# A change to a kernel

A Trainium2 kernel in Tile for eight cores. Each change is traced through the code before it is run; then its result is given, and at the end why.

## The inputs

From the reference program:

~~~python
kernel_name = 'mk_xattn_ffn_d2_seqx_r8_c8e7ea'
~~~

The reference program's inputs, by name, type and shape, before any split over the cores:

~~~text
x: bfloat16 [8, 128, 256]
ctx_2048: bfloat16 [8, 128, 256]
L0_xattn_ssm_kernel: bfloat16 [16, 256]
L0_xattn_D: bfloat16 [16]
L0_ffn_Wr: bfloat16 [256, 8]
L0_ffn_Wg: bfloat16 [8, 256, 256]
L0_ffn_Wu: bfloat16 [8, 256, 256]
L0_ffn_Wd: bfloat16 [8, 256, 256]
L1_xattn_theta_w: bfloat16 [64, 128]
L1_xattn_theta_b: bfloat16 [64]
L1_xattn_phi_w: bfloat16 [64, 128]
L1_xattn_phi_b: bfloat16 [64]
L1_xattn_g_w: bfloat16 [64, 128]
L1_xattn_g_b: bfloat16 [64]
L1_xattn_ln_gamma: bfloat16 [64, 256]
L1_xattn_ln_beta: bfloat16 [64, 256]
L1_xattn_out_w: bfloat16 [128, 64]
L1_xattn_out_b: bfloat16 [128]
L1_ffn_gate_w: bfloat16 [32, 256]
L1_ffn_w11: bfloat16 [32, 128, 256]
L1_ffn_w33: bfloat16 [32, 128, 256]
L1_ffn_w22: bfloat16 [32, 256, 128]
L1_ffn_sw1: bfloat16 [256, 256]
L1_ffn_sw2: bfloat16 [256, 256]
L1_ffn_sw3: bfloat16 [256, 256]
~~~

## The kernel

This version passes the check below.

~~~python
from concourse import mybir
import concourse.bass as bass
from concourse.kernels.custom_comms import mesh
A = mybir.ActivationFunctionType
O = mybir.AluOpType
X = mybir.AxisListType.X
BF = mybir.dt.bfloat16
HF = mybir.dt.float16
F32 = mybir.dt.float32
G = [list(range(8))]
S8 = ("core_a", "core_b", "hbm")
def input_shard_spec():
    r = {n: (S8, None, None) for n in ("x", "ctx_2048", "L1_ffn_w11", "L1_ffn_w33", "L1_ffn_w22")}
    for n in ("L1_ffn_sw1", "L1_ffn_sw3", "L1_ffn_sw2"):
        r[n] = (S8, None)
    return r
def kernel(tc, ins, outs):
    nc = tc.nc
    E = mybir.EngineType
    with tc.tile_pool(name="sb", bufs=1) as sb, tc.tile_pool(name="wk", bufs=2) as wk, tc.tile_pool(
        name="ps", bufs=2, space=bass.MemoryType.PSUM
    ) as ps, tc.tile_pool(name="acc", bufs=1, space=bass.MemoryType.PSUM) as accp, tc.tile_pool(
        name="dr", bufs=1, space=bass.MemoryType.DRAM
    ) as dr:
        wallA = sb.tile([128, 8, 4, 4, 128], BF, name="wallA")
        wallB = sb.tile([128, 8, 4, 256], BF, name="wallB")
        wallS = sb.tile([128, 8, 2, 96], BF, name="wallS")
        every = sb.tile([128, 8, 256], BF, name="every")
        with tc.collective(
            replica_groups=G, shared_outs=[wallA[:], wallB[:], wallS[:], every[:]], sems=7
        ) as co, tc.manual_schedule(engines={E.PE, E.Activation, E.Pool, E.DVE, E.SP}):
            body(tc, ins, outs, sb, wk, ps, accp, dr, wallA, wallB, wallS, every, co)
W1 = 4
W3 = (6, 2, 1, 1, 2, 2, 6, 6)
def body(tc, ins, outs, sb, wk, ps, accp, dr, wallA, wallB, wallS, every, co):
    nc = tc.nc
    V, S, P, T = nc.vector, nc.scalar, nc.gpsimd, nc.tensor
    ld = nc.sync.dma_start
    cnt = [0]
    def mtile(shape, dt, tag="m"):
        cnt[0] += 1
        return ps.tile(shape, dt, name=f"pm{cnt[0]}", tag=tag)
    def sbt(name, shape, dt):
        return sb.tile(shape, dt, name=name)
    ssm = ins["L0_xattn_ssm_kernel"]
    pad = dr.tile([2, 256], BF, name="pad")
    s_ap, p_ap = ssm[:, :], pad[:, :]
    ctx = sbt("ctx", [128, 256], BF)
    ld(ctx[:], ins["ctx_2048"][0])
    x0 = sbt("x0", [128, 256], BF)
    TT = sbt("TT", [128, 16, 256], BF)
    def loadTT(lo, hi):
        ld(TT[:, lo:hi, :], bass.AP(s_ap.tensor, s_ap.offset + lo * 256 - 127, [[1, 128], [256, hi - lo], [1, 256]]))
    loadTT(1, 4)
    ld(x0[:], ins["x"][0])
    ld(pad[:, :], ssm[0:1, :].to_broadcast([2, 256]))
    for k in (4, 8, 12):
        loadTT(k, k + 4)
    ld(TT[:, 0, :], bass.AP(p_ap.tensor, p_ap.offset + 129, [[1, 128], [1, 256]]))
    raw = {}
    for n in ("w11", "w33", "w22"):
        raw[n] = sbt("raw" + n, [128, 4 * 256], BF)
    def ownload(n):
        ld(raw[n][:].rearrange("p (e d) -> p e d", e=4), ins["L1_ffn_" + n].rearrange("e i d -> i e d"))
    ownload("w11")
    ownload("w33")
    wr = sbt("wr", [128, 2, 8], BF)
    ld(wr[:], ins["L0_ffn_Wr"].rearrange("(c p) e -> p c e", p=128))
    Wg, Wu, Wd = (sbt(n, [128, 8, 2, 256], BF) for n in ("Wg", "Wu", "Wd"))
    shst = sbt("shst", [128, 256], BF)
    thph = sbt("thph", [128, 128], BF)
    small = [(shst[k * 32 : k * 32 + 32, :], ins["L1_ffn_" + n][:, :]) for k, n in enumerate(("sw1", "sw3", "sw2", "gate_w"))]
    small += [(thph[k * 64 : k * 64 + 64, :], ins["L1_xattn_" + n][:, :]) for k, n in enumerate(("theta_w", "phi_w"))]
    gamma, beta = sbt("gamma", [128, 128], BF), sbt("beta", [128, 128], BF)
    for t, n in ((gamma, "L1_xattn_ln_gamma"), (beta, "L1_xattn_ln_beta")):
        for c in range(2):
            small.append((t[c * 64 : c * 64 + 64, :], ins[n][:, c * 128 : c * 128 + 128]))
    for half in range(2):
        for t, n in ((Wg, "L0_ffn_Wg"), (Wu, "L0_ffn_Wu"), (Wd, "L0_ffn_Wd")):
            ld(t[:, half * 4 : half * 4 + 4], ins[n][half * 4 : half * 4 + 4].rearrange("e (c p) i -> p e c i", p=128))
            for _ in range(2):
                if small:
                    ld(*small.pop(0))
    ld(
        raw["w22"][:].rearrange("p (e c i) -> p e c i", e=4, c=2),
        ins["L1_ffn_w22"].rearrange("e (c p) i -> p e c i", p=128),
    )
    ident = sbt("ident", [128, 128], BF)
    P.memset(ident[:], 1.0)
    P.affine_select(ident[:], ident[:], pattern=[[-1, 128]], compare_op=O.is_equal, fill=0.0, base=0, channel_multiplier=1)
    msk = sbt("msk", [128, 128], BF)
    P.memset(msk[:], 1.0)
    P.affine_select(msk[:], msk[:], pattern=[[1, 128]], compare_op=O.is_ge, fill=0.0, base=-127, channel_multiplier=1)
    Dc = sbt("Dc", [128, 1], BF)
    P.dma_start(Dc[:], ins["L0_xattn_D"][:].unsqueeze(1).to_broadcast([16, 8]))
    bd = sbt("bd", [128, 16, 8], BF)
    P.memset(bd[:], 1.0)
    P.affine_select(bd[:], bd[:], pattern=[[-8, 16], [0, 8]], compare_op=O.is_ge, fill=0.0, base=0, channel_multiplier=1)
    P.affine_select(bd[:], bd[:], pattern=[[8, 16], [0, 8]], compare_op=O.is_ge, fill=0.0, base=7, channel_multiplier=-1)
    mhalf = sbt("mhalf", [128, 1], F32)
    V.memset(mhalf[:], -0.5)
    fz = sbt("fz", [128, 512], BF)
    V.memset(fz[:], 0.5)
    onesr = sbt("onesr", [128, 256], BF)
    V.memset(onesr[:], 1.0)
    def warm(t, n):
        for _ in range(n):
            T.matmul(t[:], fz[:, 0:128], fz[:], start=True, stop=True, skip_group_check=True)
    onesF = sbt("onesF", [128, 128], F32)
    V.memset(onesF[:], 1.0 / 128.0)
    dmy = sbt("dmy", [128, 4], F32)
    S.activation(dmy[:, 0:1], mhalf[:], A.Silu)
    identh = sbt("identh", [128, 128], HF)
    V.tensor_copy(identh[:], ident[:])
    ident256 = sbt("ident256", [128, 128], BF)
    V.tensor_scalar(ident256[:], ident[:], 256.0, None, op0=O.mult)
    identF = sbt("identF", [128, 128], F32)
    V.tensor_copy(identF[:], ident[:])
    ident16 = sbt("ident16", [128, 128], BF)
    V.tensor_scalar(ident16[:], ident[:], 16.0, None, op0=O.mult)
    def lnstats(src, k):
        st = sbt(f"st{k}", [128, 6], F32)
        V.bn_stats(st[:], src)
        mv = sbt(f"mv{k}", [128, 2], F32)
        V.bn_aggr(mv[:], st[:])
        rs = sbt(f"rs{k}", [128, 1], F32)
        V.tensor_scalar(mv[:, 1:2], mv[:, 1:2], 1e-5, None, op0=O.add)
        P.tensor_tensor(rs[:], mv[:, 1:2], mhalf[:], op=O.pow)
        return mv, rs
    def center(src, mv, k):
        xc = sbt(f"xc{k}", [128, 256], HF)
        V.tensor_scalar(xc[:], src, mv[:, 0:1], None, op0=O.subtract)
        return xc
    def normT(xc, rs, k):
        dgr = sbt(f"dgr{k}", [128, 128], HF)
        V.tensor_scalar(dgr[:], identh[:], rs[:], None, op0=O.mult)
        d = [sbt(f"xnT{k}{c}", [128, 128], HF) for c in range(2)]
        for c in range(2):
            pt = mtile([128, 128], F32)
            T.matmul(pt[:], xc[:, c * 128 : (c + 1) * 128], dgr[:], start=True, stop=True)
            (V.tensor_copy if c == 0 else S.copy)(d[c][:], pt[:])
        return d
    def transpose2(src, name, copy):
        pt = mtile([128, 2, 128], HF)
        for c in range(2):
            T.transpose(pt[:, c, :], src[:, c * 128 : (c + 1) * 128], identh[:])
        d = sbt(name, [128, 2, 128], HF)
        copy(d[:], pt[:])
        return d
    wt = accp.tile([128, 512], F32, name="wt", tag="acc2")
    warm(wt, 3)
    crev = sbt("crev", [128, 2, 128], BF)
    V.tensor_copy(crev[:, 0, :], ctx[:, 127::-1])
    V.tensor_copy(crev[:, 1, :], ctx[:, 255:127:-1])
    ctp = mtile([128, 2, 128], F32)
    for c in range(2):
        T.matmul(ctp[:, c, :], crev[:, c, :], ident[:], start=True, stop=True)
    ctxT = sbt("ctxT", [128, 2, 128], HF)
    S.mul(ctxT[:], ctp[:], 0.25)
    q = sbt("q", [128, 256], HF)
    kv = [sbt(f"kv{c}", [128, 16, 8, 8], HF) for c in range(2)]
    def mkkv(e, c, hf):
        cc = ctxT[:, c, hf * 64 : hf * 64 + 64].rearrange("p (h i) -> p h i", i=8)
        e.tensor_tensor(
            kv[c][:, hf * 8 : hf * 8 + 8],
            cc.unsqueeze(3).to_broadcast([128, 8, 8, 8]),
            cc.unsqueeze(2).to_broadcast([128, 8, 8, 8]),
            op=O.mult,
        )
    def mask(e, k):
        lo = k * 4
        hi = k * 4 + 4
        e.tensor_tensor(
            TT[:, lo:hi, 0:128], TT[:, lo:hi, 0:128], msk[:].unsqueeze(1).to_broadcast([128, hi - lo, 128]), op=O.mult
        )
    mkkv(P, 1, 1)
    st0 = sbt("st0", [128, 6], F32)
    V.bn_stats(st0[:], x0[:])
    mkkv(V, 0, 0)
    mv0 = sbt("mv0", [128, 2], F32)
    V.bn_aggr(mv0[:], st0[:])
    V.tensor_scalar(mv0[:, 1:2], mv0[:, 1:2], 1e-5, 256.0, op0=O.add, op1=O.mult)
    rq = sbt("rq", [128, 1], F32)
    P.tensor_tensor(rq[:], mv0[:, 1:2], mhalf[:], op=O.pow)
    mkkv(V, 1, 0)
    bdD = sbt("bdD", [128, 128], BF)
    V.tensor_scalar(bdD[:], bd[:].rearrange("p a b -> p (a b)"), Dc[:], None, op0=O.mult)
    V.tensor_scalar(q[:], x0[:], mv0[:, 0:1], rq[:], op0=O.subtract, op1=O.mult)
    mkkv(P, 0, 1)
    for k in range(4):
        mask(V, k)
    wq = sbt("wq", [128, 256], HF)
    P.tensor_tensor(wq[:], ctx[:], q[:], op=O.mult)
    owz = sbt("owz", [128, 2, 128], BF)
    P.memset(owz[:], 0.0)
    gwn = sbt("gwn", [64, 128], BF)
    P.dma_start(gwn[:], ins["L1_xattn_g_w"][:, :])
    outw = sbt("outw", [128, 2, 64], BF)
    ow_ap = ins["L1_xattn_out_w"][:, :]
    P.dma_start(outw[:], bass.AP(ow_ap.tensor, ow_ap.offset, [[64, 128], [0, 2], [1, 64]]))
    sm = {}
    for n, r in (("theta_b", 64), ("phi_b", 64)):
        sm[n] = sbt(n, [r, 1], BF)
        P.dma_start(sm[n][:], ins["L1_xattn_" + n][:].unsqueeze(1))
    warm(wt, 6)
    qT = transpose2(q, "qT", S.copy)
    xr = accp.tile([128, 256], F32, name="xr", tag="acc")
    T.matmul(xr[:], ident[:], x0[:], start=True, stop=False, skip_group_check=True)
    prod = sbt("prod", [128, 2, 8, 16, 8], HF)
    for hf in range(2):
        for lc in range(2):
            yt = mtile([128, 8, 8, 8], F32, tag="g" if lc == 0 else "u")
            for h in (1, 2, 3, 4, 5, 6, 7, 0):
                hh = hf * 8 + h
                o = yt[:, h].rearrange("p i j -> p (i j)")
                r0 = kv[0][:, hh].rearrange("p i j -> p (i j)")
                r1 = kv[1][:, hh].rearrange("p i j -> p (i j)")
                if lc == 0:
                    T.matmul(o, TT[:, hh, 0:128], r0, start=True, stop=True)
                else:
                    T.matmul(o, TT[:, hh, 128:256], r0, start=True, stop=False)
                    T.matmul(o, TT[:, hh, 0:128], r1, start=False, stop=True)
            qv = qT[:, lc, hf * 64 : hf * 64 + 64].rearrange("p (h i) -> p h i", i=8)
            V.tensor_tensor(
                prod[:, lc, :, hf * 8 : hf * 8 + 8, :].rearrange("p i h j -> p h i j"),
                yt[:],
                qv.unsqueeze(3).to_broadcast([128, 8, 8, 8]),
                op=O.mult,
            )
    dps = mtile([128, 256], F32)
    T.matmul(dps[:], bdD[:], wq[:], start=True, stop=True)
    dsb = sbt("dsb", [128, 256], HF)
    S.copy(dsb[:], dps[:])
    dt_ = sbt("dt_", [128, 256], HF)
    P.tensor_tensor(dt_[:], dsb[:], ctx[:], op=O.mult)
    ownA = sbt("ownA", [128, 4, 4, 128], BF)
    ownB = sbt("ownB", [128, 4, 256], BF)
    def owntr(hf):
        pt = mtile([128, 2, 4, 128], BF)
        for k in range(2):
            for w in range(2):
                for dc in range(2):
                    o = (hf * 2 + k) * 256 + dc * 128
                    T.transpose(pt[:, k, w * 2 + dc, :], raw[("w11", "w33")[w]][:, o : o + 128], ident[:])
        S.copy(ownA[:, hf * 2 : hf * 2 + 2], pt[:])
    owntr(0)
    for lc in range(2):
        if lc == 1:
            T.matmul(xr[:], ident16[:], dt_[:], start=False, stop=False, skip_group_check=True)
        for i in range(8):
            T.matmul(
                xr[:, lc * 128 : lc * 128 + 128],
                prod[:, lc, i].rearrange("p h j -> p (h j)"),
                ident256[:],
                start=False,
                stop=(i == 7),
                skip_group_check=True,
            )
    mv1, rs1 = lnstats(xr[:], 1)
    outbr, gbr = sbt("outbr", [1, 128], BF), sbt("gbr", [1, 64], BF)
    P.dma_start(outbr[:], ins["L1_xattn_out_b"][:].unsqueeze(0))
    P.dma_start(gbr[:], ins["L1_xattn_g_b"][:].unsqueeze(0))
    xc1 = center(xr[:], mv1, 1)
    smp = mtile([128, 576], BF, tag="u")
    T.transpose(smp[:, 0:128], thph[:], ident[:])
    T.transpose(smp[:, 128:192], gwn[:], ident[:64, :64])
    T.transpose(smp[:, 192:320], outw[:].rearrange("p c l -> p (c l)"), ident[:])
    for dc in range(2):
        T.transpose(smp[:, 320 + dc * 128 : 448 + dc * 128], shst[:, dc * 128 : dc * 128 + 128], ident[:])
    smT = sbt("smT", [128, 192], BF)
    S.copy(smT[:], smp[:, 0:192])
    owntr(1)
    thp = mtile([64, 256], F32, tag="u")
    T.matmul(thp[:], smT[:, 0:64], ctx[:], start=True, stop=True)
    warm(wt, W1)
    xn1T = normT(xc1, rs1, 1)
    ownS = sbt("ownS", [128, 2, 96], BF)
    gaT = sbt("gaT", [128, 2, 32], BF)
    shv = smp[:, 320:576].rearrange("p (c f) -> p c f", c=2)
    S.copy(ownS[:], shv[:, :, 0:96])
    for c in range(2):
        S.copy(owz[c * 64 : c * 64 + 64, c, :], smp[c * 64 : c * 64 + 64, 192:320])
    theta = sbt("theta", [64, 256], HF)
    V.tensor_scalar(theta[:], thp[:], sm["theta_b"][:], None, op0=O.add)
    V.tensor_copy(gaT[:], shv[:, :, 96:128])
    def bcast(dst, src_, k, pat):
        co.remote_dma_broadcast_einops(dst, src_, remote_sem=co.sems[k], repeat=pat)
        co.wait_inc(co.sems[k], 16, acquire=[dst])
    def bcastA(k):
        bcast(wallA[:, :, 2 * k : 2 * k + 2], ownA[:, 2 * k : 2 * k + 2], k, "R p k a f -> S p R k a f")
    lp = mtile([128, 8], F32)
    for c in range(2):
        T.matmul(lp[:], xn1T[c][:], wr[:, c, :], start=(c == 0), stop=(c == 1))
    def up0(e2, mid=None):
        pts = []
        for W, tag in ((Wg, "g"), (Wu, "u")):
            pt = mtile([128, 2, 2, 128], F32, tag=tag)
            pts.append(pt)
            for e in range(2):
                for c in range(2):
                    for hc in range(2):
                        T.matmul(
                            pt[:, c, e, :],
                            W[:, e2 * 2 + e, hc, c * 128 : c * 128 + 128],
                            xn1T[hc][:],
                            start=(hc == 0),
                            stop=(hc == 1),
                        )
            if tag == "g" and mid:
                mid()
        return pts
    lg = lp
    m8 = sbt("m8", [128, 8], F32)
    V.max(m8[:], lg[:])
    nb = sbt("nb", [128, 1], F32)
    V.tensor_scalar(nb[:], m8[:, 0:1], m8[:, 1:2], -0.5, op0=O.add, op1=O.mult)
    th0 = sbt("th0", [128, 8], F32)
    S.activation(th0[:], lg[:], A.Tanh, bias=nb[:])
    sel = sbt("sel", [128, 8], F32)
    V.tensor_scalar(sel[:], lg[:], m8[:, 1:2], 0.5, op0=O.is_ge, op1=O.mult)
    c0 = sbt("c0", [128, 8], HF)
    V.scalar_tensor_tensor(c0[:], th0[:], 1.0, sel[:], op0=O.add, op1=O.mult)
    cb0 = sbt("cb0", [128, 8, 128], BF)
    fl = lambda t: t[:].rearrange("p c e t -> p c (e t)")
    def silu0(gp, up, evac):
        sg = wk.tile([128, 2, 2, 128], BF, name="sg", tag="sg")
        S.activation(sg[:], gp[:], A.Silu)
        if evac:
            us = wk.tile([128, 2, 2, 128], HF, name="us", tag="us")
            S.copy(us[:], up[:])
            up = us
        return sg, up
    def act0c(sg):
        V.tensor_scalar(sg[:], sg[:], 7.0, -7.0, op0=O.min, op1=O.max)
    def act0m(su):
        hu = wk.tile([128, 2, 2, 128], BF, name="hu", tag="hu")
        V.tensor_tensor(hu[:], su[0][:], su[1][:], op=O.mult)
        return hu
    def act0b(hu, e2, eng):
        cbv = cb0[:, e2 * 2 : e2 * 2 + 2, :].rearrange("p e t -> p (e t)").unsqueeze(1).to_broadcast([128, 2, 256])
        hc_ = sbt(f"hc_{e2}", [128, 2, 2, 128], BF)
        eng.tensor_tensor(fl(hc_), fl(hu), cbv, op=O.mult)
        return hc_
    def down0(e2, hc_):
        for e in range(2):
            for c in range(2):
                T.matmul(
                    xr[:],
                    hc_[:, c, e, :],
                    Wd[:, e2 * 2 + e, c, :],
                    start=False,
                    stop=(e2 == 3 and e == 1 and c == 1),
                    skip_group_check=True,
                )
    def cbc0(qd):
        cp = mtile([128, 4, 128], F32)
        for e in range(4):
            T.matmul(cp[:, e, :], c0[:, qd * 4 + e : qd * 4 + e + 1].to_broadcast([128, 128]), ident[:], start=True, stop=True)
        cps.append(cp)
    cps = []
    def cbe(qd):
        V.tensor_copy(cb0[:, qd * 4 : qd * 4 + 4, :], cps[qd][:])
    p0 = up0(0)
    sg0 = silu0(*p0, True)
    p1 = up0(1)
    cbc0(0)
    cbc0(1)
    sg1 = silu0(*p1, True)
    act0c(sg0[0])
    cbe(0)
    h0 = act0b(act0m(sg0), 0, V)
    p2 = up0(2)
    act0c(sg1[0])
    m1 = act0m(sg1)
    h1 = act0b(m1, 1, P)
    bcast(wallS[:], ownS[:], 3, "R p a f -> S p R a f")
    bcastA(0)
    bcastA(1)
    sg2 = silu0(*p2, True)
    p3 = up0(3)
    cbe(1)
    act0c(sg2[0])
    h2 = act0b(act0m(sg2), 2, P)
    sg3 = silu0(*p3, False)
    S.activation(dmy[:, 1:2], mhalf[:], A.Exp)
    act0c(sg3[0])
    h3 = act0b(act0m(sg3), 3, V)
    for e2, h_ in enumerate((h0, h1, h2, h3)):
        down0(e2, h_)
    mv2, rs2 = lnstats(xr[:], 2)
    xc2 = center(xr[:], mv2, 2)
    pt = mtile([128, 4, 256], BF, tag="u")
    for k in range(4):
        for c in range(2):
            o = k * 256 + c * 128
            T.transpose(pt[:, k, c * 128 : c * 128 + 128], raw["w22"][:, o : o + 128], ident[:])
    S.copy(ownB[:], pt[:])
    bcast(wallB[:], ownB[:], 2, "R p a f -> S p R a f")
    pgT = sbt("pgT", [128, 128], HF)
    V.tensor_scalar(pgT[:], smT[:, 64:192], rs2[:], None, op0=O.mult)
    wt2 = mtile([128, 512], F32)
    warm(wt2, W3[0])
    php = mtile([64, 256], F32)
    T.matmul(php[:], pgT[:, 0:64], xc2[:], start=True, stop=True)
    warm(wt2, W3[1])
    phi = sbt("phi", [64, 256], HF)
    V.tensor_scalar(phi[:], php[:], sm["phi_b"][:], None, op0=O.add)
    scp = mtile([128, 2, 256], F32, tag="g")
    for c in range(2):
        T.matmul(scp[:, c, :], theta[:, c * 128 : c * 128 + 128], phi[:], start=True, stop=True)
    gxp = mtile([128, 2, 64], F32)
    for c in range(2):
        T.matmul(gxp[:, c, :], xc2[:, c * 128 : c * 128 + 128], pgT[:, 64:128], start=True, stop=False)
        T.matmul(gxp[:, c, :], onesr[0:1, 0:128], gbr[:], start=False, stop=True)
    gx = sbt("gx", [128, 2, 65], HF)
    P.memset(gx[:, :, 64:65], 1.0)
    S.copy(gx[:, :, 0:64], gxp[:])
    stp = mtile([128, 2, 256], F32, tag="u")
    for sc in range(2):
        T.matmul(stp[:, sc, :], phi[:, sc * 128 : sc * 128 + 128], theta[:], start=(sc == 0), stop=False, skip_group_check=True)
    wt3 = accp.tile([128, 512], F32, name="wt3", tag="acc2")
    warm(wt3, W3[2])
    s13 = sbt("s13", [128, 2, 2, 256], BF)
    for wi in range(2):
        P.tensor_copy(
            s13[:, wi].rearrange("p a (r f) -> p r a f", f=32), wallS[:, :, :, wi * 32 : wi * 32 + 32]
        )
    nmx = sbt("nmx", [128, 2], BF)
    V.tensor_reduce(nmx[:], scp[:], axis=X, op=O.max, negate=True)
    pT = sbt("pT", [128, 2, 256], BF)
    for sc in range(2):
        for c in range(2):
            T.matmul(
                stp[:, sc, c * 128 : c * 128 + 128],
                nmx[:, c : c + 1].to_broadcast([128, 128]),
                ident[:],
                start=False,
                stop=True,
                skip_group_check=True,
            )
    S.activation(pT[:], stp[:], A.Exp)
    T.matmul(xr[:], ident[:], ctx[:], start=False, stop=False, skip_group_check=True)
    T.matmul(xr[:], outbr[:], onesr[0:1, :], start=False, stop=False, skip_group_check=True)
    warm(wt3, W3[3])
    ttps = []
    for c in range(2):
        ttp = mtile([128, 65], F32)
        for sc in range(2):
            T.matmul(ttp[:], pT[:, sc, c * 128 : c * 128 + 128], gx[:, sc, :], start=(sc == 0), stop=(sc == 1))
        ttps.append(ttp)
    rsm = sbt("rsm", [128, 2], F32)
    for c in (1, 0):
        V.reciprocal(rsm[:, c : c + 1], ttps[c][:, 64:65])
    tt = sbt("tt", [128, 2, 64], HF)
    S.mul(tt[:, 1, :], ttps[1][:, 0:64], rsm[:, 1:2])
    V.tensor_scalar(tt[:, 0, :], ttps[0][:, 0:64], rsm[:, 0:1], None, op0=O.mult)
    S.activation(dmy[:, 2:3], mhalf[:], A.Silu)
    warm(wt3, W3[4])
    ttf = tt[:].rearrange("p c l -> p (c l)")
    st = sbt("lst", [128, 6], F32)
    V.bn_stats(st[:], ttf)
    sq = sbt("sq", [128, 2], F32)
    V.bn_aggr(sq[:], st[:])
    V.scalar_tensor_tensor(sq[:, 1:2], sq[:, 0:1], sq[:, 0:1], sq[:, 1:2], op0=O.mult, op1=O.add)
    warm(wt3, W3[5])
    mmp = mtile([128, 2], F32)
    T.matmul(mmp[:], onesF[:], sq[:], start=True, stop=True)
    tx = mtile([128, 128], HF)
    T.transpose(tx[:], ttf, identh[:])
    warm(wt3, W3[6])
    ngm = sbt("ngm", [128, 1], F32)
    V.tensor_scalar(ngm[:], mmp[:, 0:1], -1.0, None, op0=O.mult)
    vv = sbt("vv", [128, 1], F32)
    e2 = sbt("e2", [128, 1], F32)
    V.tensor_scalar(e2[:], mmp[:, 1:2], 1e-5, None, op0=O.add)
    V.scalar_tensor_tensor(vv[:], mmp[:, 0:1], ngm[:], e2[:], op0=O.mult, op1=O.add)
    lrs = sbt("lrs", [128, 1], F32)
    P.tensor_tensor(lrs[:], vv[:], mhalf[:], op=O.pow)
    z = sbt("z", [128, 128], F32)
    V.scalar_tensor_tensor(z[:], tx[:], ngm[:], gamma[:], op0=O.add, op1=O.mult)
    z2 = sbt("z2", [128, 128], F32)
    V.scalar_tensor_tensor(z2[:], z[:], lrs[:], beta[:], op0=O.mult, op1=O.add)
    hr = sbt("hr", [128, 128], BF)
    V.tensor_scalar(hr[:], z2[:], 0.0, None, op0=O.max)
    for c in range(2):
        T.matmul(xr[:, c * 128 : c * 128 + 128], owz[:, c, :], hr[:], start=False, stop=True, skip_group_check=True)
    mv3, rs3 = lnstats(xr[:], 3)
    xc3 = center(xr[:], mv3, 3)
    warm(wt3, W3[7])
    xn3T = normT(xc3, rs3, 3)
    gtp = mtile([128, 32], F32)
    for c in range(2):
        T.matmul(gtp[:], xn3T[c][:], gaT[:, c, :], start=(c == 0), stop=(c == 1))
    gp = mtile([128, 4, 128], F32, tag="g")
    up = mtile([128, 4, 128], F32, tag="u")
    for wi, pt in ((0, gp), (1, up)):
        for e in range(2):
            for dc in range(2):
                T.matmul(
                    pt[:, e, :], s13[:, wi, dc, e * 128 : e * 128 + 128], xn3T[dc][:], start=(dc == 0), stop=(dc == 1)
                )
    th1 = sbt("th1", [128, 32], F32)
    S.activation(th1[:], gtp[:], A.Tanh, scale=0.5)
    gm = sbt("gm", [128, 8], F32)
    gv = gtp[:].rearrange("p (g k) -> p g k", k=4)
    V.tensor_reduce(gm[:], gv, axis=X, op=O.max)
    gs = sbt("gs", [128, 8], F32)
    V.max(gs[:], gm[:])
    sig = sbt("sig", [128, 32], F32)
    V.tensor_scalar(sig[:], th1[:], 0.5, 0.50000006, op0=O.mult, op1=O.add)
    pen = sbt("pen", [128, 8], F32)
    V.tensor_scalar(pen[:], gm[:], gs[:, 3:4], -1e30, op0=O.is_lt, op1=O.mult)
    ml = sbt("ml", [128, 32], F32)
    V.tensor_tensor(
        ml[:].rearrange("p (g k) -> p g k", k=4), gv, pen[:].unsqueeze(2).to_broadcast([128, 8, 4]), op=O.add
    )
    sgs = sbt("sgs", [128, 2, 128], BF)
    S.activation(sgs[:], gp[:, 0:2, :], A.Silu)
    t8 = sbt("t8", [128, 8], F32)
    V.max(t8[:], ml[:])
    ws = sbt("ws", [128, 32], BF)
    wsum = sbt("wsum", [128, 1], F32)
    rk = lambda t: t[:].rearrange("p (r k) -> p r k", k=4)
    V.scalar_tensor_tensor(
        ws[:].rearrange("p (k r) -> p r k", r=8), rk(ml), t8[:, 5:6], rk(sig), op0=O.is_ge, op1=O.mult, accum_out=wsum[:]
    )
    hsh = sbt("hsh", [128, 2, 128], BF)
    V.tensor_tensor(hsh[:], sgs[:], up[:, 0:2, :], op=O.mult)
    y1 = accp.tile([128, 256], F32, name="y1", tag="acc2")
    hh = []
    def up1(gi):
        k, r0 = gi // 2, (gi % 2) * 4
        gp = mtile([128, 4, 128], F32, tag="g")
        up = mtile([128, 4, 128], F32, tag="u")
        for wi, pt in ((0, gp), (2, up)):
            for e in range(4):
                for dc in range(2):
                    T.matmul(pt[:, e, :], wallA[:, r0 + e, k, wi + dc, :], xn3T[dc][:], start=(dc == 0), stop=(dc == 1))
        return gp, up
    def silu1(gp):
        sg = wk.tile([128, 4, 128], BF, name="sg4", tag="sg4")
        S.activation(sg[:], gp[:], A.Silu)
        return sg
    def mul1(gi, sg, up):
        hu = sbt(f"hu4_{gi}", [128, 4, 128], BF)
        V.tensor_tensor(hu[:], sg[:], up[:], op=O.mult)
        return hu
    def cmul1(gi, hu):
        hc_ = sbt(f"hc4_{gi}", [128, 4, 128], BF)
        V.tensor_tensor(hc_[:], hu[:], cb[:, gi * 4 : gi * 4 + 4, :], op=O.mult)
        hh.append(hc_)
    def down1(gi):
        k, r0 = gi // 2, (gi % 2) * 4
        for e in range(4):
            T.matmul(y1[:], hh[gi][:, e, :], wallB[:, r0 + e, k, :], start=(gi == 0 and e == 0), stop=(gi == 7 and e == 3))
    pp = up1(0)
    sgc = silu1(pp[0])
    hus = []
    cd = dr.tile([32, 128], BF, name="cd")
    c1T = sbt("c1T", [32, 128], BF)
    cb = sbt("cb", [128, 32, 128], BF)
    for gi in range(8):
        nx = up1(gi + 1) if gi < 7 else None
        if gi == 0:
            ctp1 = mtile([32, 128], BF)
            T.transpose(ctp1[:], ws[:], ident[:])
            S.copy(c1T[:], ctp1[:])
            ld(cd[:, :], c1T[:])
            cda = cd[:, :]
            for h in range(4):
                ld(cb[:, h * 8 : h * 8 + 8, :], bass.AP(cda.tensor, cda.offset + h * 1024, [[0, 128], [128, 8], [1, 128]]))
        hus.append(mul1(gi, sgc, pp[1]))
        if gi == 0:
            rw = sbt("rw", [128, 1], F32)
            V.reciprocal(rw[:], wsum[:])
            V.tensor_scalar(rw[:], rw[:], 2.5, None, op0=O.mult)
        if gi >= 5:
            cmul1(gi - 5, hus[gi - 5])
        if nx:
            sgc = silu1(nx[0])
        pp = nx
    for c in range(2):
        T.matmul(xr[:], hsh[:, c, :], wallS[:, :, c, 64:96], start=False, stop=(c == 1), skip_group_check=True)
    x3s = sbt("x3s", [128, 256], F32)
    S.copy(x3s[:], xr[:])
    for gi in range(8):
        if gi >= 3:
            cmul1(gi, hus[gi])
        down1(gi)
    x4 = sbt("x4", [128, 256], BF)
    V.scalar_tensor_tensor(x4[:], y1[:], rw[:], x3s[:], op0=O.mult, op1=O.add)
    cuts = ((0, 32), (32, 80), (80, 128))
    for h, (a, b) in enumerate(cuts):
        bcast(every[a:b], x4[a:b, :], 4 + h, "R p f -> S p R f")
    ov = outs[0].rearrange("b p l -> p b l")
    for a, b in cuts:
        ld(ov[a:b], every[a:b])
~~~

## The check

Each version is built for the chip and then run in the instruction-level simulator with its race detector on. The run must end, and the outputs must be finite and agree with the reference within bounds. A version can fail by a data race, a semaphore race, a deadlock, NaN or inf, wrong values, a read of memory that it has not written, or a refusal by the build. The simulator fills memory that was never written with NaN and refuses most reads of bytes that still belong to an earlier tile. Tile gives a tile its slot at its first write; tiles of one tag take their slots in the order in which the code first writes them, while other ready work may be reordered; a deadlock over slots is found when the kernel is built. The race detector takes semaphore waits and drains, with what follows from them, as order. Queue order serves between TensorE's matmuls and transposes, except in the row-tile case below; on another engine it does not order a compute instruction's write after an earlier compute instruction's read, whatever the distance. It also counts as data races, when nothing orders them, two engines on one PSUM bank and 32-partition quadrant, reads included; two matmuls from different row tiles of one tiling mode into one bank and quadrant; and two Pool instructions in which different Q7 cores both read or both write the same 16 partitions, the cores being counted from each operand's start partition. A wait on an engine's compute instruction covers its earlier compute instructions. Most reads of SBUF or PSUM bytes last written under another tensor's name are refused, padding included.

## Change 1, to the kernel above

~~~diff
--- before.py
+++ after.py
@@ -48,15 +48,16 @@
     ctx = sbt("ctx", [128, 256], BF)
     ld(ctx[:], ins["ctx_2048"][0])
     x0 = sbt("x0", [128, 256], BF)
+    ld(pad[:, :], ssm[0:1, :].to_broadcast([2, 256]))
     TT = sbt("TT", [128, 16, 256], BF)
     def loadTT(lo, hi):
         ld(TT[:, lo:hi, :], bass.AP(s_ap.tensor, s_ap.offset + lo * 256 - 127, [[1, 128], [256, hi - lo], [1, 256]]))
     loadTT(1, 4)
     ld(x0[:], ins["x"][0])
-    ld(pad[:, :], ssm[0:1, :].to_broadcast([2, 256]))
-    for k in (4, 8, 12):
-        loadTT(k, k + 4)
+    loadTT(4, 8)
     ld(TT[:, 0, :], bass.AP(p_ap.tensor, p_ap.offset + 129, [[1, 128], [1, 256]]))
+    loadTT(8, 12)
+    loadTT(12, 16)
     raw = {}
     for n in ("w11", "w33", "w22"):
         raw[n] = sbt("raw" + n, [128, 4 * 256], BF)
@@ -167,28 +168,26 @@
             cc.unsqueeze(2).to_broadcast([128, 8, 8, 8]),
             op=O.mult,
         )
-    def mask(e, k):
-        lo = k * 4
-        hi = k * 4 + 4
+    def mask(e, lo, hi):
         e.tensor_tensor(
             TT[:, lo:hi, 0:128], TT[:, lo:hi, 0:128], msk[:].unsqueeze(1).to_broadcast([128, hi - lo, 128]), op=O.mult
         )
-    mkkv(P, 1, 1)
+    mkkv(V, 0, 0)
     st0 = sbt("st0", [128, 6], F32)
     V.bn_stats(st0[:], x0[:])
-    mkkv(V, 0, 0)
     mv0 = sbt("mv0", [128, 2], F32)
     V.bn_aggr(mv0[:], st0[:])
     V.tensor_scalar(mv0[:, 1:2], mv0[:, 1:2], 1e-5, 256.0, op0=O.add, op1=O.mult)
     rq = sbt("rq", [128, 1], F32)
     P.tensor_tensor(rq[:], mv0[:, 1:2], mhalf[:], op=O.pow)
+    mkkv(P, 0, 1)
     mkkv(V, 1, 0)
+    V.tensor_scalar(q[:], x0[:], mv0[:, 0:1], rq[:], op0=O.subtract, op1=O.mult)
+    mkkv(P, 1, 1)
+    for a, b in ((1, 4), (4, 8), (0, 1), (8, 12), (12, 16)):
+        mask(V, a, b)
     bdD = sbt("bdD", [128, 128], BF)
     V.tensor_scalar(bdD[:], bd[:].rearrange("p a b -> p (a b)"), Dc[:], None, op0=O.mult)
-    V.tensor_scalar(q[:], x0[:], mv0[:, 0:1], rq[:], op0=O.subtract, op1=O.mult)
-    mkkv(P, 0, 1)
-    for k in range(4):
-        mask(V, k)
     wq = sbt("wq", [128, 256], HF)
     P.tensor_tensor(wq[:], ctx[:], q[:], op=O.mult)
     owz = sbt("owz", [128, 2, 128], BF)
@@ -206,7 +205,7 @@
     qT = transpose2(q, "qT", S.copy)
     xr = accp.tile([128, 256], F32, name="xr", tag="acc")
     T.matmul(xr[:], ident[:], x0[:], start=True, stop=False, skip_group_check=True)
-    prod = sbt("prod", [128, 2, 8, 16, 8], HF)
+    prod = sbt("prod", [128, 2, 16, 8, 8], HF)
     for hf in range(2):
         for lc in range(2):
             yt = mtile([128, 8, 8, 8], F32, tag="g" if lc == 0 else "u")
@@ -221,11 +220,12 @@
                     T.matmul(o, TT[:, hh, 128:256], r0, start=True, stop=False)
                     T.matmul(o, TT[:, hh, 0:128], r1, start=False, stop=True)
             qv = qT[:, lc, hf * 64 : hf * 64 + 64].rearrange("p (h i) -> p h i", i=8)
+            if lc == 1:
+                ye = sbt(f"ye{hf}", [128, 8, 8, 8], HF)
+                S.copy(ye[:], yt[:])
+                yt = ye
             V.tensor_tensor(
-                prod[:, lc, :, hf * 8 : hf * 8 + 8, :].rearrange("p i h j -> p h i j"),
-                yt[:],
-                qv.unsqueeze(3).to_broadcast([128, 8, 8, 8]),
-                op=O.mult,
+                prod[:, lc, hf * 8 : hf * 8 + 8], yt[:], qv.unsqueeze(2).to_broadcast([128, 8, 8, 8]), op=O.mult
             )
     dps = mtile([128, 256], F32)
     T.matmul(dps[:], bdD[:], wq[:], start=True, stop=True)
@@ -250,7 +250,7 @@
         for i in range(8):
             T.matmul(
                 xr[:, lc * 128 : lc * 128 + 128],
-                prod[:, lc, i].rearrange("p h j -> p (h j)"),
+                prod[:, lc].rearrange("p h j i -> p (h j) i")[:, :, i],
                 ident256[:],
                 start=False,
                 stop=(i == 7),
@@ -261,28 +261,9 @@
     P.dma_start(outbr[:], ins["L1_xattn_out_b"][:].unsqueeze(0))
     P.dma_start(gbr[:], ins["L1_xattn_g_b"][:].unsqueeze(0))
     xc1 = center(xr[:], mv1, 1)
-    smp = mtile([128, 576], BF, tag="u")
-    T.transpose(smp[:, 0:128], thph[:], ident[:])
-    T.transpose(smp[:, 128:192], gwn[:], ident[:64, :64])
-    T.transpose(smp[:, 192:320], outw[:].rearrange("p c l -> p (c l)"), ident[:])
-    for dc in range(2):
-        T.transpose(smp[:, 320 + dc * 128 : 448 + dc * 128], shst[:, dc * 128 : dc * 128 + 128], ident[:])
-    smT = sbt("smT", [128, 192], BF)
-    S.copy(smT[:], smp[:, 0:192])
     owntr(1)
-    thp = mtile([64, 256], F32, tag="u")
-    T.matmul(thp[:], smT[:, 0:64], ctx[:], start=True, stop=True)
     warm(wt, W1)
     xn1T = normT(xc1, rs1, 1)
-    ownS = sbt("ownS", [128, 2, 96], BF)
-    gaT = sbt("gaT", [128, 2, 32], BF)
-    shv = smp[:, 320:576].rearrange("p (c f) -> p c f", c=2)
-    S.copy(ownS[:], shv[:, :, 0:96])
-    for c in range(2):
-        S.copy(owz[c * 64 : c * 64 + 64, c, :], smp[c * 64 : c * 64 + 64, 192:320])
-    theta = sbt("theta", [64, 256], HF)
-    V.tensor_scalar(theta[:], thp[:], sm["theta_b"][:], None, op0=O.add)
-    V.tensor_copy(gaT[:], shv[:, :, 96:128])
     def bcast(dst, src_, k, pat):
         co.remote_dma_broadcast_einops(dst, src_, remote_sem=co.sems[k], repeat=pat)
         co.wait_inc(co.sems[k], 16, acquire=[dst])
@@ -373,20 +354,42 @@
     act0c(sg1[0])
     m1 = act0m(sg1)
     h1 = act0b(m1, 1, P)
-    bcast(wallS[:], ownS[:], 3, "R p a f -> S p R a f")
-    bcastA(0)
-    bcastA(1)
     sg2 = silu0(*p2, True)
     p3 = up0(3)
     cbe(1)
     act0c(sg2[0])
     h2 = act0b(act0m(sg2), 2, P)
+    shp = mtile([128, 2, 128], BF)
+    for dc in range(2):
+        T.transpose(shp[:, dc, :], shst[:, dc * 128 : dc * 128 + 128], ident[:])
+    smp = mtile([128, 320], BF)
+    T.transpose(smp[:, 0:128], thph[:], ident[:])
+    T.transpose(smp[:, 128:192], gwn[:], ident[:64, :64])
+    T.transpose(smp[:, 192:320], outw[:].rearrange("p c l -> p (c l)"), ident[:])
+    ownS = sbt("ownS", [128, 2, 96], BF)
+    gaT = sbt("gaT", [128, 2, 32], BF)
     sg3 = silu0(*p3, False)
+    S.copy(ownS[:], shp[:, :, 0:96])
+    bcast(wallS[:], ownS[:], 3, "R p a f -> S p R a f")
+    bcastA(0)
+    bcastA(1)
+    smT = sbt("smT", [128, 192], BF)
+    S.copy(smT[:], smp[:, 0:192])
     S.activation(dmy[:, 1:2], mhalf[:], A.Exp)
     act0c(sg3[0])
-    h3 = act0b(act0m(sg3), 3, V)
-    for e2, h_ in enumerate((h0, h1, h2, h3)):
-        down0(e2, h_)
+    m3 = act0m(sg3)
+    h3 = act0b(m3, 3, V)
+    down0(0, h0)
+    down0(1, h1)
+    thp = mtile([64, 256], F32, tag="u")
+    T.matmul(thp[:], smT[:, 0:64], ctx[:], start=True, stop=True)
+    down0(2, h2)
+    down0(3, h3)
+    theta = sbt("theta", [64, 256], HF)
+    S.activation(theta[:], thp[:], A.Identity, bias=sm["theta_b"][:])
+    S.copy(gaT[:], shp[:, :, 96:128])
+    for c in range(2):
+        S.copy(owz[c * 64 : c * 64 + 64, c, :], smp[c * 64 : c * 64 + 64, 192:320])
     mv2, rs2 = lnstats(xr[:], 2)
     xc2 = center(xr[:], mv2, 2)
     pt = mtile([128, 4, 256], BF, tag="u")
~~~

### Trace

1. The hunks, in diff order.
 - Loads: `ld(pad...)` moves ahead of `loadTT(1, 4)`. The `TT[:, 0, :]` load now follows `loadTT(4, 8)`.
 - `mask` takes `lo, hi`. The `mkkv`, `q` and `bdD` instructions are reordered on V and P, and `mkkv(1, 1)` and `mkkv(0, 1)` swap places on P.
 - `prod` changes from `[128, 2, 8, 16, 8]` to `[128, 2, 16, 8, 8]`.
 - For `lc == 1`, PSUM `yt` (tag u) is copied to a new `ye{hf}` in fp16. `qv` broadcasts on another axis.
 - The `xr` matmuls take a stationary operand with step 8.
 - The `smp`/`thp`/`ownS`/`gaT`/`owz`/`theta` block leaves the area before `normT`.
 - The block reappears between `h2` and `mv2`, as `shp` and `smp` (tag m) and `thp` (tag u). `theta` becomes a ScalarE Identity with a bias, and the three broadcasts move after `ownS`.

2. Loads. Does every part of `TT` still arrive before it is used? The loads cover 1–4, 4–8, 0, 8–12 and 12–16, so all 16 slices have a writer. `TT[:, 0, :]` reads `pad`, written by an earlier `ld` on the same queue. Queue order does not order this read of `pad` after the earlier DMA's write, so a semaphore wait is needed. `p_ap.tensor` names the same DRAM tile, and Tile derives the read-after-write from tile accesses; the distance between the DMAs plays no part. The offset `129` with row step 1 reads at most 129+127+255 = 511, the last of 512 elements.

3. Masks. The pairs (1,4), (4,8), (0,1), (8,12), (12,16) touch each slice exactly once, so none is masked twice or missed. For (0,1) the shape is `[128, 1, 128]` on both operands. All of them precede the matmuls on `TT` in code, so those matmuls take dependencies on them. Masking only columns 0:128 is unchanged.

4. V and P order at the start. P runs `pow` for `rq`, then `mkkv(0,1)`, `mkkv(1,1)`, then `wq`. V runs `mkkv(0,0)`, stats, aggregation, `mkkv(1,0)`, `q`, masks, `bdD`. `q` waits for `rq`; P's `pow` waits for V's aggregation, which is earlier on V than `q`. `bdD` waits for `Dc` and `bd`, issued much earlier on P. There is no cycle. All four quarters of `kv` are written: (0,0), (0,1), (1,0), (1,1).

5. Index order in `prod`. Previously prod[i,h,j] = y[h,i,j]·q[h,i]. Now `qv.unsqueeze(2)` gives q on the last axis, so prod[h,a,b] = y[h,a,b]·q[h,b]. Are a and b swapped wrongly? `kv` is `cc.unsqueeze(3)` times `cc.unsqueeze(2)`, the product of cc[i] and cc[j], symmetric in i and j. `yt` is linear in it, hence symmetric too. The matmul view `"p h j i -> p (h j) i"` at `[:, :, i]` takes y[h,j,i]·q[h,i], the former value in the former column order h*8+j. For i=0 the columns are elements 0, 8, …, 1016; for i=7 they are 7, …, 1023, within the 1024 of one `lc`. The step of 8 elements lies along the partition's row, and dim 0 keeps its 128 partitions, so the operand is legal.

6. `ye`. ScalarE reads one PSUM bank (512 fp32) and writes 1024 bytes in SBUF under a name per `hf`; V then reads it with `qT`. Could fp16 overflow or cost accuracy? `ctxT` is scaled by 0.25, so `kv` is a sixteenth of ctx². `prod` was already rounded to fp16 and is y times a q carrying a factor 1/16, so y is about 16 times larger than numbers already held in fp16. The magnitude of the kernel weights is not printed, but overflow would need `y` above 65504. One more rounding of 2^-11 is below the bf16 roundings elsewhere. SBUF growth is 2 KiB, against large tiles totalling roughly 120–150 KiB.
 On S, `qT`'s copy precedes the `ye` copies; the u slot is freed by the copy and the PE needs no later S result for it.

7. Tags in the moved block. Tag m after `normT` runs `lp`, `cp0`, `cp1`, `shp`, `smp`, `wt2`, `php`. With two slots, `cp1` takes the slot of `lp`, read by `max`, `th0` and `sel`. `shp` takes `cp0`'s, freed by `cbe(0)`. `smp` takes `cp1`'s, freed by `cbe(1)` on V. Does `cbe(1)` wait for anything behind `smp` on PE? V reaches it after `m1`, which needs `sg1` and its `us`, from PE's `p1`, issued before. No cycle there.
 `wt2` waits for `shp`: the `ownS` and `gaT` copies on S. `php` waits for `smp`: `smT` and the `owz` copies. S reaches the `gaT` and `owz` copies after `theta`, which needs `thp` on PE, issued before `wt2`. That chain runs forward.

8. Tag u: p0, p1, p2, p3, `thp`, `pt`, `stp`. `thp` takes p2's slot, freed by the `us` copy in `silu0(*p2, True)`. `pt` takes p3's, freed by `act0m(sg3)` on V, which waits only for S's `sg3`. `stp` takes `thp`'s, freed by `theta`. PE's `thp` matmul waits for `smT` on S; S's preceding items are `sg3`, `ownS` and `smT`, needing `p3`, `shp` and `smp`, all earlier on PE. The `wk` slots: the `hu` of `m3` replaces `m1`'s, freed by P's `h1`, placed before the broadcasts. No deadlock appears.

9. First reads. `ownS` is written wholly from `shp[:, :, 0:96]` before `bcast(wallS...)`. `ownA` is written by both `owntr` before `bcastA`. `gaT` receives columns 96:128 and is read much later. `owz` is zeroed by P, then its two quadrant blocks are copied at matching partitions, before `hr` uses it. `pgT` reads `smT[:, 64:192]`, written. Does the old `shv` view survive anywhere? Its uses are replaced by `shp`; none remains in the printed code.

10. PSUM banks. `shp` is 512 bytes and `smp` 640, each padded to its own bank. Only S reads either, after PE's transposes. `thp` sits in its own u bank, so its `start=True` clears none of `xr`'s bits in the acc bank; `down0(2)` continues to accumulate. The bf16 transposes write contiguous even runs. `xr` keeps `start=False` throughout.

11. `theta` as `S.activation(theta[:], thp[:], A.Identity, bias=sm["theta_b"][:])`. The bias is `[64, 1]` bf16, whereas `nb` in the printed code is fp32. Is bf16 allowed? The Trainium skill's ScalarE activation-table page allows bias as a per-partition SBUF pointer and names bf16 or fp32 operands, without saying outright which dtype the pointer may have. Its 64 partitions match `thp`. Identity is fma(x, 1, bias), equal to the former add. This stays a modest build risk. Identity belongs to the cheap fillers, so any active set serves it.

12. Broadcasts. Order 3, 0, 1, 2 and the semaphores are unchanged, each with its own `wait_inc` of 16 and `acquire`. The moved triggers need `ownS` from S, which waits on no remote result. `s13` and `up1` read the walls afterwards. The bodies of `co` are not printed.

13. Weighing. No missing writer, cycle or wrong index was found. The riskiest new access is the bf16 bias of `theta`, whose values and shape are right. The reordered `prod` is closed by the symmetry of `mkkv`. The forecast is a pass, with a build refusal over the bias as the main remaining doubt.

Verdict before the run: it passes the check (chance of passing: 83 in 100).

### Result

The version passed the check.

## Why change 1 passed

A near version deadlocked:

~~~text
concourse.bass_interp.DeadlockException: Deadlock detected!
Tile pm25_541 (needed by I-542, InstMatmult from kernel.py::385) is waiting for a slot of tag 'm' of pool 'ps' (bufs=2); all of that tag's slots are held by pm23_507, pm24_510.
If the tiles on a line above must be live at the same time, raise bufs= for their tag or give some of them another tag.
Core 0, ins I-543, InstMatmult from kernel.py::328 deadlocked waiting for instruction I-542, InstMatmult from kernel.py::385 to start in instruction I-543
Core 0, ins I-544, InstMatmult from kernel.py::328 deadlocked waiting for instruction I-543, InstMatmult from kernel.py::328 to start in instruction I-544
[cut]
~~~

From that version to this one:

~~~diff
--- before.py
+++ after.py
@@ -382,5 +382,5 @@
     down0(0, h0)
     down0(1, h1)
-    thp = mtile([64, 256], F32)
+    thp = mtile([64, 256], F32, tag="u")
     T.matmul(thp[:], smT[:, 0:64], ctx[:], start=True, stop=True)
     down0(2, h2)
~~~

The tightest place is the moved block's slots. By the count in `mtile`, `shp` is `pm23`, `smp` is `pm24` and `thp` is `pm25`. Both holders of tag m keep late readers on ScalarE: `S.copy(gaT[:], shp[:, :, 96:128])` and the two `owz` copies from `smp`. These stand after `S.activation(theta[:], thp[:], ...)`, which needs `thp`.

In the near version `thp` also took tag m. Its message says `pm25_541` waits for a slot of tag 'm' (bufs=2) while `pm23_507` and `pm24_510` hold both. `thp` needed `shp` or `smp` released; those releases need the `gaT` copy and the `owz` copies, all queued on S behind `theta`, which needs `thp`.

`tag="u"` breaks the cycle. The u order is p2, p3, `thp`, so `thp` takes p2's slot. The last reader of that slot is `S.copy(us[:], up[:])` in `silu0(*p2, True)`, earlier on S than `theta`. `pt` then takes p3's slot, freed by `act0m(sg3)` on V.

The deciding rule comes from the message and the code: a tile needs a free slot of its tag at first write, and under `manual_schedule` S keeps the written order. In the kernel before the change, `smp` and `thp` both used tag u, and no other tile of that tag was first written between them there.

On a chip. No chip run of this version is shown, and a pass in the simulator leaves that open.

The trace in hindsight. The forecast was right. Step 8 decided it: `thp` takes p2's u slot, freed by the earlier `us` copy; step 7 traced the m tiles correctly.

Three steps have false words. Step 1, "leaves the area before `normT`": `ownS`, `gaT`, the `owz` copies and `theta` stood after `xn1T = normT(...)`. Step 8, `act0m(sg3)` on V "waits only for S's `sg3`": it also reads p3's `up` from PE and needs a `hu` slot freed by P's `h1`, which the same step names later. Step 10, "`xr` keeps `start=False` throughout": its first matmul, `ident` with `x0`, has `start=True`.

The pass settles step 11's doubt on the bf16 bias for the build and the simulator, and step 6's fp16 doubt for this test's inputs. Step 12 rested on the unprinted body of `co`.

To carry over. When PSUM evacuations move later on an in-order engine, list each tag's live tiles and check that no tile needed by an earlier instruction on that engine waits for a slot whose last reader is queued behind that instruction.
